# A change to a kernel

A Trainium2 kernel in raw Bass. Each change is traced through the code before it is run; then its result is given, and at the end why.

## The inputs

From the reference program:

~~~python
kernel_name = 'mk_conv_seq_d1_conv_nhwc768_1b4fcf'
_drawn_inputs = setup_inputs
def setup_inputs(seed: int = 0):
    np.random.seed(seed)
    _w = jnp.asarray
    def _rec_inputs():
        import jax
        import jax.numpy as jnp
        _gk = jax.random.key(seed)
        x = -4.65e-05 + 0.9999 * jax.random.normal(jax.random.fold_in(_gk, 1), (4, 128, 128, 768), jnp.float32)
        return x
    x = _rec_inputs()
    def _L0_conv_setup():
        import jax, jax.numpy as jnp
        import numpy as np
        HIDDEN = 768
        NUM_BLOCKS = 8
        BLOCK = HIDDEN // NUM_BLOCKS
        FACTOR = 1
        LAMBDA = 0.01
        SCALE = 0.02
        def _softshrink(v, lam):
            return jnp.sign(v) * jnp.maximum(jnp.abs(v) - lam, 0.0)
        key = jax.random.key(seed)
        k0, k1, k2, k3, k4 = jax.random.split(key, 5)
        B, H, W, C = (4, 128, 128, HIDDEN)
        x = jax.random.normal(k0, (B, H, W, C), dtype=jnp.float32)
        w1 = SCALE * jax.random.normal(k1, (2, NUM_BLOCKS, BLOCK, BLOCK * FACTOR), dtype=jnp.float32)
        b1 = SCALE * jax.random.normal(k2, (2, NUM_BLOCKS, BLOCK * FACTOR), dtype=jnp.float32)
        w2 = SCALE * jax.random.normal(k3, (2, NUM_BLOCKS, BLOCK * FACTOR, BLOCK), dtype=jnp.float32)
        b2 = SCALE * jax.random.normal(k4, (2, NUM_BLOCKS, BLOCK), dtype=jnp.float32)
        return {'x': x, 'w1': w1, 'b1': b1, 'w2': w2, 'b2': b2}
    _L0_conv_all = _L0_conv_setup()
    _L0_conv_in = {k: v for k, v in _L0_conv_all.items() if k in ('w1', 'b1', 'w2', 'b2', )}
    del _L0_conv_all
    return {
        "x": x,
        "L0_conv_w1": _L0_conv_in["w1"],
        "L0_conv_b1": _L0_conv_in["b1"],
        "L0_conv_w2": _L0_conv_in["w2"],
        "L0_conv_b2": _L0_conv_in["b2"],
    }
def setup_inputs(seed=0):
    import zlib
    import numpy as np
    out = dict(_drawn_inputs(seed))
    spreads = {}
    factors = {'L0_conv_b1': 8.0}
    for name, (base, spread) in spreads.items():
        noise = np.random.default_rng([zlib.crc32(name.encode()), seed]).standard_normal(out[name].shape)
        drawn = base * np.exp(spread * noise) if base else spread * noise
        out[name] = jnp.asarray(drawn.astype(out[name].dtype))
    for name, factor in factors.items():
        out[name] = (out[name] * factor).astype(out[name].dtype)
    return out
~~~

## The kernel

This version passes the check below.

~~~python
from contextlib import ExitStack
import numpy as np
import concourse.bass as bass
from concourse import mybir
F32 = mybir.dt.float32
F32R = mybir.dt.float32r
ALU = mybir.AluOpType
ACT = mybir.ActivationFunctionType
IMAGES, SIZE, HIDDEN, BLOCKS = 4, 128, 768, 8
BLOCK = HIDDEN // BLOCKS
UNITS = IMAGES * BLOCKS
HALF = SIZE // 2
LAMBDA = 0.01
FW_EVEN, FW_ODD, FH, IH, FLIP_RE, FLIP_IM, IW_COS, IW_SIN = (slice(SIZE * i, SIZE * (i + 1)) for i in range(8))
STEPS = [(0, HALF)] + [(k, k + 1) for k in range(1, HALF - 1, 2)] + [(HALF - 1,)]
NS = len(STEPS)
FLIP_AT = 6
A_SLOTS = 4
NA = SIZE // A_SLOTS
CHUNK = 4
NQ = BLOCK // CHUNK
RING = 3
LAG = RING - 1
F_SLOTS = [(0, HALF + 1), (HALF + 1, SIZE)]
FQ = len(F_SLOTS)
NF = NQ * FQ
PIECES = [(1, 16), (17, 32), (33, 48), (49, HALF - 1)]
ROWS = [[(0, 17), (112, 128)], [(17, 33), (96, 112)], [(33, 49), (80, 96)], [(49, 80)]]
NP = len(PIECES)
FOLD_ROWS = 8
NFOLD = 2 * NP
NROWS = sum(map(len, ROWS))
A_ORDER = [g for i in range(NA // 2) for g in (i, NA - 1 - i)]
SEGMENTS = [(0, 0, BLOCK, 0, 0), (0, BLOCK, SIZE, 1, 0), (1, 0, HALF, 1, SIZE - BLOCK), (1, HALF, SIZE, 0, 0),
            (2, 0, BLOCK - HALF, 0, HALF), (2, BLOCK - HALF, SIZE, 1, 0)]
W2_COLUMNS = [0, 0, 2 * BLOCK, 4 * BLOCK, 6 * BLOCK, 6 * BLOCK]
NEGATED = [(BLOCK, SIZE, 0), (0, HALF, 2 * BLOCK), (BLOCK - HALF, HALF, 6 * BLOCK), (HALF, SIZE, 6 * BLOCK)]
def constants():
    k = np.arange(SIZE)
    cos = np.cos(2 * np.pi * np.outer(k, k) / SIZE)
    sin = np.sin(2 * np.pi * np.outer(k, k) / SIZE)
    kw = np.arange(1, HALF)
    even = np.zeros((SIZE, SIZE))
    even[:, 0], even[:, 1] = cos[:, 0], cos[:, HALF]
    even[:, 2::2], even[:, 3::2] = cos[:, kw], -sin[:, kw]
    odd = np.zeros((SIZE, SIZE))
    odd[:, 0:-2:2], odd[:, 1:-2:2] = sin[:, kw], cos[:, kw]
    odd[:, -2], odd[:, -1] = cos[:, 0], cos[:, HALF]
    fh = np.concatenate([cos[:HALF + 1], sin[HALF + 1:]])
    fh[[0, HALF]] /= 2
    ih = np.concatenate([cos[:, :HALF + 1], -sin[:, HALF + 1:]], axis=1)
    iw_cos, iw_sin = np.zeros((SIZE, SIZE)), np.zeros((SIZE, SIZE))
    iw_cos[0], iw_cos[1] = cos[0], cos[HALF]
    iw_sin[0], iw_sin[1] = -cos[0], -cos[HALF]
    iw_cos[2::2], iw_cos[3::2] = 2 * cos[kw], -2 * sin[kw]
    iw_sin[2::2], iw_sin[3::2] = -2 * sin[kw], -2 * cos[kw]
    flip = np.eye(SIZE)[(-k) % SIZE]
    scale = 1.0 / SIZE
    parts = [even * scale, odd * scale, fh, ih, (np.eye(SIZE) + flip) / 2, (np.eye(SIZE) - flip) / 2,
             iw_cos * scale, iw_sin * scale]
    return np.concatenate(parts, axis=1).astype(np.float32)
def fourier_mlp(nc, x, w1, b1, w2, b2, dft, out):
    with ExitStack() as ctx:
        def sb(name, shape, dtype=F32):
            return ctx.enter_context(nc.sbuf_tensor(name, shape, dtype))
        def sem(name):
            return ctx.enter_context(nc.semaphore(name))
        xs = [sb(f"x{i}", [SIZE, SIZE, BLOCK]) for i in range(2)]
        spectrum = sb("spectrum", [SIZE, (SIZE + 2) * SIZE])
        U = spectrum[:, :].rearrange("p (j s) -> p j s", s=SIZE)
        mixed = [sb(f"mixed{i}", [SIZE, 2, 2 * BLOCK]) for i in range(2)]
        hidden = [sb(f"hidden{i}", [SIZE, 3, SIZE]) for i in range(2)]
        biased = [sb(f"biased{i}", [SIZE, 4, BLOCK]) for i in range(2)]
        clipped = [sb(f"clipped{i}", [SIZE, 4, BLOCK]) for i in range(2)]
        real_kw = sb("real_kw", [SIZE, 4, BLOCK])
        sums_high, sums_low = (sb(f"sums_{x}", [SIZE, RING, SIZE, CHUNK], F32R) for x in ("high", "low"))
        doubled = sb("doubled", [SIZE, FOLD_ROWS, BLOCK])
        mats = sb("mats", [SIZE, 6 * SIZE])
        iw_high, iw_low = (sb(f"iw_{x}", [SIZE, 2, SIZE], F32R) for x in ("high", "low"))
        w1t = [sb(f"w1t{i}", [BLOCK, 3 * BLOCK]) for i in range(2)]
        w2t = [sb(f"w2t{i}", [SIZE, 8 * BLOCK]) for i in range(2)]
        b1t = [sb(f"b1t{i}", [SIZE, 3]) for i in range(2)]
        b2t = [sb(f"b2t{i}", [SIZE, 4, BLOCK]) for i in range(2)]
        psum = ctx.enter_context(nc.psum_tensor("psum", [SIZE, 8, 512], F32))
        def bank(i, p=SIZE, n=512):
            return psum[0:p, i, 0:n]
        def bank_a(g):
            return bank(4 + g % 4, BLOCK)
        def bank_b(s):
            return bank(s % 2, SIZE, 4 * BLOCK).rearrange("p (k y) -> p k y", k=2)
        def bank_c(s):
            return bank(2 + s % 2, SIZE, 3 * SIZE).rearrange("p (t y) -> p t y", t=3)
        def bank_d(s):
            return bank(4 + s % 2, SIZE, 4 * BLOCK)
        bank_flip = bank(6, SIZE, 2 * BLOCK).rearrange("p (k c) -> p k c", k=2)
        def bank_e(q):
            return bank(4 + q % 4).rearrange("p (c h) -> p h c", h=SIZE)
        def bank_f(q, j):
            lo, hi = F_SLOTS[j]
            return bank(FQ * (q % 2) + j, SIZE, (hi - lo) * CHUNK).rearrange("p (h c) -> p h c", c=CHUNK)
        x_loaded = [[sem(f"x_loaded{i}_{p}") for p in range(NP)] for i in range(2)]
        x_folded = [sem(f"x_folded{i}") for i in range(2)]
        x_stored = [sem(f"x_stored{i}") for i in range(2)]
        w_loaded = [sem(f"w_loaded{i}") for i in range(2)]
        W_LOADS = 1 + 3 * len(SEGMENTS) + 2
        mats_loaded, iw_loaded = sem("mats_loaded"), sem("iw_loaded")
        iw_split = sem("iw_split")
        padding_set = sem("padding_set")
        w_negated = sem("w_negated")
        u_zeroed = sem("u_zeroed")
        a_done, a_copied = sem("a_done"), sem("a_copied")
        b_done, b_copied = sem("b_done"), sem("b_copied")
        c_done, relu_done = sem("c_done"), sem("relu_done")
        d_done, bias_added, clip_done, shrunk = sem("d_done"), sem("bias_added"), sem("clip_done"), sem("shrunk")
        flip_done, flip_copied = sem("flip_done"), sem("flip_copied")
        e_done, high_copied, low_copied = sem("e_done"), sem("high_copied"), sem("low_copied")
        f_done, f_added = sem("f_done"), sem("f_added")
        pool_steps, dve_sums = sem("pool_steps"), sem("dve_sums")
        unfold_even, unfolded = sem("unfold_even"), sem("unfolded")
        block = ctx.enter_context(nc.Block())
        PAIRS = UNITS // 2
        PER_IMAGE = BLOCKS // 2
        def channels(m, par):
            return bass.ds((m % PER_IMAGE) * (2 * BLOCK) + par * BLOCK, BLOCK)
        def pixels(t, m, par):
            return t[m // PER_IMAGE].rearrange("h w c -> w h c")[:, :, channels(m, par)]
        def mirrored(t, lo, hi):
            return t[:, SIZE - hi:SIZE - lo + 1, :][:, ::-1, :]
        def tiles(s):
            return 3 if len(STEPS[s]) == 2 else 2
        @block.sync
        def _(sp):
            def load_x(m, par):
                src = pixels(x, m, par)
                for p, rows in enumerate(ROWS):
                    for lo, hi in rows:
                        sp.dma_start(xs[par][:, lo:hi, :], src[:, lo:hi, :]).then_inc(x_loaded[par][p], 16)
            def load_w(m, par):
                blk = (m % PER_IMAGE) * 2 + par
                def put(dst, src):
                    sp.dma_start(dst, src).then_inc(w_loaded[par], 16)
                put(w1t[par][:, BLOCK:].rearrange("p (r o) -> p r o", r=2), w1[:, blk].rearrange("r i o -> i r o"))
                for (tile, lo, hi, r, c), col in zip(SEGMENTS, W2_COLUMNS):
                    rows = slice(c, c + hi - lo)
                    for half in range(2):
                        put(w2t[par][lo:hi, col + half * BLOCK:col + (half + 1) * BLOCK], w2[half ^ r, blk, rows])
                    with nc.allow_non_contiguous_dma(reason="a bias on each partition"):
                        put(b1t[par][lo:hi, tile:tile + 1], b1[r, blk, rows].unsqueeze(1))
                for k in range(2):
                    put(b2t[par][:, 2 * k:2 * k + 2], b2[:, blk].partition_broadcast(SIZE))
            def store(m, par):
                dst = pixels(out, m, par)
                for i, rows in enumerate(ROWS):
                    sp.wait_ge(unfolded, (m * 2 + par) * NP + (i + 1))
                    for lo, hi in rows:
                        sp.dma_start(dst[:, lo:hi, :], xs[par][:, lo:hi, :]).then_inc(x_stored[par], 16)
            sp.dma_start(mats[:, :], dft[:, 0:6 * SIZE]).then_inc(mats_loaded, 16)
            sp.dma_start(biased[0][:, :, :].rearrange("p a b -> p (a b)")[:, 0:2 * SIZE],
                         dft[:, 6 * SIZE:]).then_inc(iw_loaded, 16)
            load_x(0, 0)
            load_w(0, 0)
            load_x(0, 1)
            load_w(0, 1)
            with sp.Fori(0, PAIRS - 1) as m:
                for par in range(2):
                    store(m, par)
                    sp.wait_ge(x_stored[par], (m + 1) * (16 * NROWS))
                    load_x(m + 1, par)
                    load_w(m + 1, par)
            for par in range(2):
                store(PAIRS - 1, par)
            for par in range(2):
                sp.wait_ge(x_stored[par], PAIRS * 16 * NROWS)
        @block.gpsimd
        def _(pool):
            def fold(m, par):
                t = xs[par]
                steps = (m * 2 + par - 1) * (2 * NFOLD)
                for i in range(NFOLD):
                    lo, hi = i * FOLD_ROWS + 1, min((i + 1) * FOLD_ROWS, HALF - 1)
                    if i % 2 == 0:
                        pool.wait_ge(x_loaded[par][i // 2], (m + 1) * (16 * len(ROWS[i // 2])))
                    up, down, twice = t[:, lo:hi + 1, :], mirrored(t, lo, hi), doubled[:, 0:hi + 1 - lo]
                    if i > 0:
                        pool.wait_ge(x_folded[par], m * NFOLD + i)
                    pool.tensor_tensor(twice, down, down, ALU.add).then_inc(pool_steps, 1)
                    pool.tensor_tensor(up, up, down, ALU.add).then_inc(pool_steps, 1)
                    ends = t[:, 0:1] if i == 0 else t[:, HALF:HALF + 1]
                    if i in (0, NFOLD - 1):
                        pool.tensor_tensor(ends, ends, ends, ALU.add)
                    pool.wait_ge(pool_steps, steps + 2 * (i + 1))
                    pool.tensor_tensor(down, up, twice, ALU.subtract).then_inc(x_folded[par], 1)
            fold(0, 1)
            with pool.Fori(1, PAIRS) as m:
                for par in range(2):
                    pool.wait_ge(x_folded[1 - par], (m + par) * NFOLD)
                    fold(m, par)
        @block.scalar
        def _(act):
            with act.Fori(0, PAIRS) as m:
                for par in range(2):
                    n = m * 2 + par
                    for i, g in enumerate(A_ORDER):
                        act.wait_ge(a_done, n * NA + (i + 1))
                        src = bank_a(i).rearrange("p (s j) -> p j s", s=A_SLOTS)
                        lo = g * A_SLOTS
                        if lo < HALF:
                            last = act.activation(U[0:BLOCK, 0:SIZE, lo:lo + A_SLOTS], src, ACT.Copy)
                        elif lo == HALF:
                            act.activation(U[0:BLOCK, 0:SIZE, lo:lo + 1], src[:, :, 0:1], ACT.Copy)
                            last = act.activation(U[0:BLOCK, 2:SIZE + 2, lo + 1:lo + A_SLOTS], src[:, :, 1:], ACT.Copy)
                        else:
                            last = act.activation(U[0:BLOCK, 2:SIZE + 2, lo:lo + A_SLOTS], src, ACT.Copy)
                        last.then_inc(a_copied, 1)
                    act.wait_ge(w_loaded[par], (m + 1) * W_LOADS * 16)
                    for s in range(NS + 1):
                        if s < NS:
                            k = len(STEPS[s])
                            act.wait_ge(b_done, n * NS + (s + 1))
                            act.activation(mixed[s % 2][:, 0:k], bank_b(s)[:, 0:k], ACT.Copy).then_inc(b_copied, 1)
                        if s > 0:
                            t = s - 1
                            act.wait_ge(c_done, n * NS + (t + 1))
                            for tile in range(tiles(t)):
                                last = act.activation(hidden[t % 2][:, tile], bank_c(t)[:, tile], ACT.Relu,
                                                      bias=b1t[par][:, tile:tile + 1])
                            last.then_inc(relu_done, 1)
                        if s == FLIP_AT + 1:
                            act.wait_ge(flip_done, n + 1)
                            act.activation(U[:, 0:2, 0:BLOCK], bank_flip, ACT.Copy).then_inc(flip_copied, 1)
                    for q in range(NQ):
                        act.wait_ge(e_done, n * NQ + (q + 1))
                        act.activation(sums_high[:, q % RING], bank_e(q), ACT.Copy).then_inc(high_copied, 1)
        @block.vector
        def _(dve):
            for t in w2t:
                dve.memset(t[HALF:SIZE, 2 * BLOCK:4 * BLOCK], 0.0).then_inc(padding_set, 1)
                dve.memset(t[0:HALF, 4 * BLOCK:6 * BLOCK], 0.0).then_inc(padding_set, 1)
            iw = biased[0][:, :, :].rearrange("p a b -> p (a b)")[:, 0:2 * SIZE].rearrange("p (a b) -> p a b", a=2)
            dve.wait_ge(iw_loaded, 16)
            dve.tensor_copy(iw_high[:, :, :], iw).then_inc(iw_split, 1)
            dve.wait_ge(iw_split, 1)
            dve.tensor_tensor(iw_low[:, :, :], iw, iw_high[:, :, :], ALU.subtract).then_inc(iw_split, 1)
            t = xs[0]
            for i, (lo, hi) in enumerate(PIECES):
                up, down = t[:, lo:hi + 1, :], mirrored(t, lo, hi)
                dve.wait_ge(x_loaded[0][i], 16 * len(ROWS[i]))
                dve.tensor_tensor(up, up, down, ALU.add).then_inc(dve_sums, 1)
                ends = t[:, 0:1] if i == 0 else t[:, HALF:HALF + 1]
                if i in (0, NP - 1):
                    dve.tensor_tensor(ends, ends, ends, ALU.add)
                dve.wait_ge(dve_sums, i + 1)
                dve.scalar_tensor_tensor(down, down, -2.0, up, op0=ALU.mult, op1=ALU.add).then_inc(x_folded[0], 2)
            with dve.Fori(0, PAIRS) as m:
                for par in range(2):
                    n = m * 2 + par
                    t = xs[par]
                    dve.memset(U[0:BLOCK, SIZE:SIZE + 2, 0:HALF + 1], 0.0).then_inc(u_zeroed, 1)
                    dve.memset(U[0:BLOCK, 0:2, HALF + 1:SIZE], 0.0).then_inc(u_zeroed, 1)
                    dve.wait_ge(w_loaded[par], (m + 1) * W_LOADS * 16)
                    w1_im = slice(0, BLOCK)
                    dve.tensor_scalar(w1t[par][:, w1_im], w1t[par][:, 2 * BLOCK:], -1.0, None,
                                      ALU.mult).then_inc(w_negated, 1)
                    for lo, hi, col in NEGATED:
                        part = w2t[par][lo:hi, col:col + BLOCK]
                        dve.tensor_scalar(part, part, -1.0, None, ALU.mult).then_inc(w_negated, 1)
                    for s, kws in enumerate(STEPS):
                        rows = 2 * len(kws)
                        v, c = biased[s % 2][:, 0:rows], clipped[s % 2][:, 0:rows]
                        dve.wait_ge(d_done, n * NS + (s + 1))
                        dve.tensor_tensor(v, bank_d(s).rearrange("p (k c) -> p k c", c=BLOCK)[:, 0:rows],
                                          b2t[par][:, 0:rows], ALU.add).then_inc(bias_added, 1)
                        dve.wait_ge(bias_added, n * NS + (s + 1))
                        dve.tensor_scalar(c, v, LAMBDA, -LAMBDA, ALU.min, ALU.max).then_inc(clip_done, 1)
                        dve.wait_ge(clip_done, n * NS + (s + 1))
                        dst = real_kw[:, :, :] if s == 0 else U[:, 2 * kws[0]:2 * kws[0] + rows, 0:BLOCK]
                        dve.tensor_tensor(dst, v, c, ALU.subtract).then_inc(shrunk, 1)
                    for q in range(NQ + LAG):
                        if q < NQ:
                            dve.wait_ge(high_copied, n * NQ + (q + 1))
                            dve.tensor_tensor(sums_low[:, q % RING], bank_e(q), sums_high[:, q % RING],
                                              ALU.subtract).then_inc(low_copied, 1)
                        if q >= LAG:
                            c = (q - LAG) * CHUNK
                            for j, (lo, hi) in enumerate(F_SLOTS):
                                dve.wait_ge(f_done, n * NF + ((q - LAG) * FQ + (j + 1)))
                                part = t[:, lo:hi, c:c + CHUNK]
                                dve.scalar_tensor_tensor(part, part, 0.5, bank_f(q - LAG, j), op0=ALU.mult,
                                                         op1=ALU.add).then_inc(f_added, 1)
                    dve.wait_ge(f_added, n * NF + NF)
                    for lo, hi in PIECES:
                        dve.tensor_tensor(t[:, lo:hi + 1, :], t[:, lo:hi + 1, :], mirrored(t, lo, hi),
                                          ALU.add).then_inc(unfold_even, 1)
                    for i, (lo, hi) in enumerate(PIECES):
                        dve.wait_ge(unfold_even, n * NP + (i + 1))
                        dve.scalar_tensor_tensor(mirrored(t, lo, hi), mirrored(t, lo, hi), -2.0, t[:, lo:hi + 1, :],
                                                 op0=ALU.mult, op1=ALU.add).then_inc(unfolded, 1)
        @block.tensor
        def _(pe):
            def mat(columns):
                return mats[:, columns]
            def stage_a(m, par, n):
                for at, g in enumerate(A_ORDER):
                    if at % (NA // NP) == 0:
                        pe.wait_ge(x_folded[par], m * NFOLD + 2 * (at // (NA // NP) + 1))
                    if at >= 4:
                        pe.wait_ge(a_copied, n * NA + (at - 3))
                    for i in range(A_SLOTS):
                        slot = g * A_SLOTS + i
                        last = pe.matmul(bank_a(at)[:, i * SIZE:(i + 1) * SIZE], xs[par][:, slot, :],
                                         mat(FW_EVEN if slot <= HALF else FW_ODD), start=True, stop=True)
                    last.then_inc(a_done, 1)
            def stage_b(par, n, s):
                if s == 0:
                    pe.wait_ge(w_negated, (n + 1) * (1 + len(NEGATED)))
                    pe.wait_ge(u_zeroed, n * 2 + 2)
                    pe.wait_ge(a_copied, n * NA + NA)
                    pe.wait_ge(f_added, n * NF)
                if s >= 2:
                    pe.wait_ge(b_copied, n * NS + (s - 1))
                for k, kw in enumerate(STEPS[s]):
                    re, im = (kw // HALF, SIZE + kw // HALF) if kw % HALF == 0 else (2 * kw, 2 * kw + 1)
                    pe.matmul(bank_b(s)[:, k], U[0:BLOCK, re], w1t[par][:, BLOCK:], start=True, stop=False)
                    last = pe.matmul(bank_b(s)[:, k], U[0:BLOCK, im], w1t[par][:, :2 * BLOCK], start=False, stop=True)
                last.then_inc(b_done, 1)
            def stage_c(n, s):
                pe.wait_ge(b_copied, n * NS + (s + 1))
                if s >= 2:
                    pe.wait_ge(relu_done, n * NS + (s - 1))
                flat = mixed[s % 2][:, :, :].rearrange("p k y -> p (k y)")
                for tile in range(tiles(s)):
                    last = pe.matmul(bank_c(s)[:, tile], flat[:, tile * SIZE:(tile + 1) * SIZE], mat(FH),
                                     start=True, stop=True)
                last.then_inc(c_done, 1)
            def stage_d(par, n, s):
                pe.wait_ge(relu_done, n * NS + (s + 1))
                if s >= 2:
                    pe.wait_ge(bias_added, n * NS + (s - 1))
                one, both = 2 * BLOCK, len(STEPS[s]) * 2 * BLOCK
                h, w, sums_d = hidden[s % 2], w2t[par], bank_d(s)
                pe.matmul(sums_d[:, 0:both], h[:, 1], w[:, one:one + both], start=True, stop=False)
                last = pe.matmul(sums_d[:, 0:one], h[:, 0], w[:, 0:one], start=False, stop=both == one)
                if both > one:
                    last = pe.matmul(sums_d[:, one:both], h[:, 2], w[:, 3 * one:], start=False, stop=True)
                last.then_inc(d_done, 1)
            def flip(n):
                pe.wait_ge(shrunk, n * NS + 1)
                pe.matmul(bank_flip, mat(FLIP_RE), real_kw[:, 0::2], start=True, stop=False)
                pe.matmul(bank_flip, mat(FLIP_IM), real_kw[:, 1::2], start=False, stop=True).then_inc(flip_done, 1)
            def stage_e(n, q):
                if q == 0:
                    pe.wait_ge(shrunk, n * NS + NS)
                    pe.wait_ge(flip_copied, n + 1)
                if q >= 4:
                    pe.wait_ge(low_copied, n * NQ + (q - 3))
                for i in range(CHUNK):
                    last = pe.matmul(bank_e(q)[:, :, i], U[:, 0:SIZE, q * CHUNK + i], mat(IH), start=True, stop=True)
                last.then_inc(e_done, 1)
            def stage_f(n, q):
                pe.wait_ge(low_copied, n * NQ + (q + 1))
                for j, (lo, hi) in enumerate(F_SLOTS):
                    if q >= 2:
                        pe.wait_ge(f_added, n * NF + ((q - 2) * FQ + (j + 1)))
                    high, low = sums_high[:, q % RING, lo:hi], sums_low[:, q % RING, lo:hi]
                    pe.matmul(bank_f(q, j), iw_high[:, j], high, start=True, stop=False)
                    pe.matmul(bank_f(q, j), iw_high[:, j], low, start=False, stop=False)
                    pe.matmul(bank_f(q, j), iw_low[:, j], high, start=False, stop=True).then_inc(f_done, 1)
            pe.wait_ge(iw_split, 2)
            pe.wait_ge(mats_loaded, 16)
            pe.wait_ge(padding_set, 2 * len(w2t))
            with pe.Fori(0, PAIRS) as m:
                for par in range(2):
                    n = m * 2 + par
                    stage_a(m, par, n)
                    for s in range(NS + 2):
                        if s < NS:
                            stage_b(par, n, s)
                        if 1 <= s <= NS:
                            stage_c(n, s - 1)
                        if s >= 2:
                            stage_d(par, n, s - 2)
                        if s == FLIP_AT:
                            flip(n)
                    for q in range(NQ + LAG):
                        if q < NQ:
                            stage_e(n, q)
                        if q >= LAG:
                            stage_f(n, q - LAG)
INPUTS = ["x", "L0_conv_w1", "L0_conv_b1", "L0_conv_w2", "L0_conv_b2"]
def kernel(**inputs):
    import concourse.bacc as bacc
    from concourse.bass_utils import run_bass_kernel_spmd
    nc = bacc.Bacc("TRN2", target_bir_lowering=False, num_devices=1)
    arrays = {name: np.ascontiguousarray(inputs[name]) for name in INPUTS}
    arrays["dft"] = constants()
    args = [nc.dram_tensor(name, a.shape, F32, kind="ExternalInput").ap() for name, a in arrays.items()]
    out = nc.dram_tensor("out", arrays["x"].shape, F32, kind="ExternalOutput").ap()
    fourier_mlp(nc, *args, out)
    result = run_bass_kernel_spmd(nc, [arrays], core_ids=[0])
    return result.results[0]["out"]
~~~

## The check

Each version is built for the chip and then run in the instruction-level simulator with its race detector on. The run must end, and the outputs must be finite and agree with the reference within bounds. A version can fail by a data race, a semaphore race, a deadlock, NaN or inf, wrong values, a read of memory that it has not written, or a refusal by the build. The simulator fills memory that was never written with NaN and refuses most reads of bytes that still belong to an earlier tile.

## Change 1, to the kernel above

~~~diff
--- before.py
+++ after.py
@@ -14,7 +14,6 @@
 FW_EVEN, FW_ODD, FH, IH, FLIP_RE, FLIP_IM, IW_COS, IW_SIN = (slice(SIZE * i, SIZE * (i + 1)) for i in range(8))
 STEPS = [(0, HALF)] + [(k, k + 1) for k in range(1, HALF - 1, 2)] + [(HALF - 1,)]
 NS = len(STEPS)
-FLIP_AT = 6
 A_SLOTS = 4
 NA = SIZE // A_SLOTS
 CHUNK = 4
@@ -33,8 +32,8 @@
 A_ORDER = [g for i in range(NA // 2) for g in (i, NA - 1 - i)]
 SEGMENTS = [(0, 0, BLOCK, 0, 0), (0, BLOCK, SIZE, 1, 0), (1, 0, HALF, 1, SIZE - BLOCK), (1, HALF, SIZE, 0, 0),
             (2, 0, BLOCK - HALF, 0, HALF), (2, BLOCK - HALF, SIZE, 1, 0)]
-W2_COLUMNS = [0, 0, 2 * BLOCK, 4 * BLOCK, 6 * BLOCK, 6 * BLOCK]
-NEGATED = [(BLOCK, SIZE, 0), (0, HALF, 2 * BLOCK), (BLOCK - HALF, HALF, 6 * BLOCK), (HALF, SIZE, 6 * BLOCK)]
+W2_COLUMNS = [tile * 2 * BLOCK for tile, *_ in SEGMENTS]
+NEGATED = [(BLOCK, SIZE, 0), (0, HALF, 2 * BLOCK), (BLOCK - HALF, HALF, 4 * BLOCK), (HALF, SIZE, 4 * BLOCK)]
 def constants():
     k = np.arange(SIZE)
     cos = np.cos(2 * np.pi * np.outer(k, k) / SIZE)
@@ -69,7 +68,9 @@
         spectrum = sb("spectrum", [SIZE, (SIZE + 2) * SIZE])
         U = spectrum[:, :].rearrange("p (j s) -> p j s", s=SIZE)
         mixed = [sb(f"mixed{i}", [SIZE, 2, 2 * BLOCK]) for i in range(2)]
-        hidden = [sb(f"hidden{i}", [SIZE, 3, SIZE]) for i in range(2)]
+        hidden = [sb(f"hidden{i}", [SIZE, 2, SIZE]) for i in range(2)]
+        hidden_high, hidden_low = ([sb(f"hidden_{x}{i}", [SIZE, SIZE], F32R) for i in range(2)] for x in ("high", "low"))
+        relu1 = [sb(f"relu1_{i}", [SIZE, SIZE]) for i in range(2)]
         biased = [sb(f"biased{i}", [SIZE, 4, BLOCK]) for i in range(2)]
         clipped = [sb(f"clipped{i}", [SIZE, 4, BLOCK]) for i in range(2)]
         real_kw = sb("real_kw", [SIZE, 4, BLOCK])
@@ -78,14 +79,16 @@
         mats = sb("mats", [SIZE, 6 * SIZE])
         iw_high, iw_low = (sb(f"iw_{x}", [SIZE, 2, SIZE], F32R) for x in ("high", "low"))
         w1t = [sb(f"w1t{i}", [BLOCK, 3 * BLOCK]) for i in range(2)]
-        w2t = [sb(f"w2t{i}", [SIZE, 8 * BLOCK]) for i in range(2)]
+        w2t = [sb(f"w2t{i}", [SIZE, 6 * BLOCK]) for i in range(2)]
+        w2_high, w2_low = (sb(f"w2_{x}", [SIZE, 4 * BLOCK], F32R) for x in ("high", "low"))
         b1t = [sb(f"b1t{i}", [SIZE, 3]) for i in range(2)]
-        b2t = [sb(f"b2t{i}", [SIZE, 4, BLOCK]) for i in range(2)]
+        b2t = [sb(f"b2t{i}", [SIZE, 2, BLOCK]) for i in range(2)]
         psum = ctx.enter_context(nc.psum_tensor("psum", [SIZE, 8, 512], F32))
         def bank(i, p=SIZE, n=512):
             return psum[0:p, i, 0:n]
-        def bank_a(g):
-            return bank(4 + g % 4, BLOCK)
+        AHEAD = 2
+        def bank_a(par, at):
+            return bank(2 + at if par == 1 and at < AHEAD else 4 + at % 4, BLOCK)
         def bank_b(s):
             return bank(s % 2, SIZE, 4 * BLOCK).rearrange("p (k y) -> p k y", k=2)
         def bank_c(s):
@@ -95,18 +98,20 @@
         bank_flip = bank(6, SIZE, 2 * BLOCK).rearrange("p (k c) -> p k c", k=2)
         def bank_e(q):
             return bank(4 + q % 4).rearrange("p (c h) -> p h c", h=SIZE)
-        def bank_f(q, j):
+        F_TURNS = [1, 2]
+        def bank_f(par, q, j):
             lo, hi = F_SLOTS[j]
-            return bank(FQ * (q % 2) + j, SIZE, (hi - lo) * CHUNK).rearrange("p (h c) -> p h c", c=CHUNK)
+            return bank(FQ * (q % F_TURNS[par]) + j, SIZE, (hi - lo) * CHUNK).rearrange("p (h c) -> p h c", c=CHUNK)
         x_loaded = [[sem(f"x_loaded{i}_{p}") for p in range(NP)] for i in range(2)]
         x_folded = [sem(f"x_folded{i}") for i in range(2)]
         x_stored = [sem(f"x_stored{i}") for i in range(2)]
         w_loaded = [sem(f"w_loaded{i}") for i in range(2)]
-        W_LOADS = 1 + 3 * len(SEGMENTS) + 2
+        W_LOADS = 1 + 3 * len(SEGMENTS) + 1
         mats_loaded, iw_loaded = sem("mats_loaded"), sem("iw_loaded")
         iw_split = sem("iw_split")
         padding_set = sem("padding_set")
-        w_negated = sem("w_negated")
+        w_negated, w2_split = sem("w_negated"), sem("w2_split")
+        relu1_done, low_done = sem("relu1_done"), sem("low_done")
         u_zeroed = sem("u_zeroed")
         a_done, a_copied = sem("a_done"), sem("a_copied")
         b_done, b_copied = sem("b_done"), sem("b_copied")
@@ -146,8 +151,7 @@
                         put(w2t[par][lo:hi, col + half * BLOCK:col + (half + 1) * BLOCK], w2[half ^ r, blk, rows])
                     with nc.allow_non_contiguous_dma(reason="a bias on each partition"):
                         put(b1t[par][lo:hi, tile:tile + 1], b1[r, blk, rows].unsqueeze(1))
-                for k in range(2):
-                    put(b2t[par][:, 2 * k:2 * k + 2], b2[:, blk].partition_broadcast(SIZE))
+                put(b2t[par][:, :, :], b2[:, blk].partition_broadcast(SIZE))
             def store(m, par):
                 dst = pixels(out, m, par)
                 for i, rows in enumerate(ROWS):
@@ -202,7 +206,7 @@
                     n = m * 2 + par
                     for i, g in enumerate(A_ORDER):
                         act.wait_ge(a_done, n * NA + (i + 1))
-                        src = bank_a(i).rearrange("p (s j) -> p j s", s=A_SLOTS)
+                        src = bank_a(par, i).rearrange("p (s j) -> p j s", s=A_SLOTS)
                         lo = g * A_SLOTS
                         if lo < HALF:
                             last = act.activation(U[0:BLOCK, 0:SIZE, lo:lo + A_SLOTS], src, ACT.Copy)
@@ -221,21 +225,21 @@
                         if s > 0:
                             t = s - 1
                             act.wait_ge(c_done, n * NS + (t + 1))
+                            parts = [hidden[t % 2][:, 0], hidden_high[t % 2][:, :], hidden[t % 2][:, 1]]
                             for tile in range(tiles(t)):
-                                last = act.activation(hidden[t % 2][:, tile], bank_c(t)[:, tile], ACT.Relu,
+                                last = act.activation(parts[tile], bank_c(t)[:, tile], ACT.Relu,
                                                       bias=b1t[par][:, tile:tile + 1])
                             last.then_inc(relu_done, 1)
-                        if s == FLIP_AT + 1:
-                            act.wait_ge(flip_done, n + 1)
-                            act.activation(U[:, 0:2, 0:BLOCK], bank_flip, ACT.Copy).then_inc(flip_copied, 1)
+                    act.wait_ge(flip_done, n + 1)
+                    act.activation(U[:, 0:2, 0:BLOCK], bank_flip, ACT.Copy).then_inc(flip_copied, 1)
                     for q in range(NQ):
                         act.wait_ge(e_done, n * NQ + (q + 1))
                         act.activation(sums_high[:, q % RING], bank_e(q), ACT.Copy).then_inc(high_copied, 1)
         @block.vector
         def _(dve):
-            for t in w2t:
-                dve.memset(t[HALF:SIZE, 2 * BLOCK:4 * BLOCK], 0.0).then_inc(padding_set, 1)
-                dve.memset(t[0:HALF, 4 * BLOCK:6 * BLOCK], 0.0).then_inc(padding_set, 1)
+            for t in (w2_high, w2_low):
+                dve.memset(t[HALF:SIZE, 0:2 * BLOCK], 0.0).then_inc(padding_set, 1)
+                dve.memset(t[0:HALF, 2 * BLOCK:], 0.0).then_inc(padding_set, 1)
             iw = biased[0][:, :, :].rearrange("p a b -> p (a b)")[:, 0:2 * SIZE].rearrange("p (a b) -> p a b", a=2)
             dve.wait_ge(iw_loaded, 16)
             dve.tensor_copy(iw_high[:, :, :], iw).then_inc(iw_split, 1)
@@ -254,7 +258,7 @@
             with dve.Fori(0, PAIRS) as m:
                 for par in range(2):
                     n = m * 2 + par
-                    t = xs[par]
+                    x_unit = xs[par]
                     dve.memset(U[0:BLOCK, SIZE:SIZE + 2, 0:HALF + 1], 0.0).then_inc(u_zeroed, 1)
                     dve.memset(U[0:BLOCK, 0:2, HALF + 1:SIZE], 0.0).then_inc(u_zeroed, 1)
                     dve.wait_ge(w_loaded[par], (m + 1) * W_LOADS * 16)
@@ -264,17 +268,39 @@
                     for lo, hi, col in NEGATED:
                         part = w2t[par][lo:hi, col:col + BLOCK]
                         dve.tensor_scalar(part, part, -1.0, None, ALU.mult).then_inc(w_negated, 1)
-                    for s, kws in enumerate(STEPS):
-                        rows = 2 * len(kws)
-                        v, c = biased[s % 2][:, 0:rows], clipped[s % 2][:, 0:rows]
-                        dve.wait_ge(d_done, n * NS + (s + 1))
-                        dve.tensor_tensor(v, bank_d(s).rearrange("p (k c) -> p k c", c=BLOCK)[:, 0:rows],
-                                          b2t[par][:, 0:rows], ALU.add).then_inc(bias_added, 1)
-                        dve.wait_ge(bias_added, n * NS + (s + 1))
-                        dve.tensor_scalar(c, v, LAMBDA, -LAMBDA, ALU.min, ALU.max).then_inc(clip_done, 1)
-                        dve.wait_ge(clip_done, n * NS + (s + 1))
-                        dst = real_kw[:, :, :] if s == 0 else U[:, 2 * kws[0]:2 * kws[0] + rows, 0:BLOCK]
-                        dve.tensor_tensor(dst, v, c, ALU.subtract).then_inc(shrunk, 1)
+                    dve.wait_ge(w_negated, (n + 1) * (1 + len(NEGATED)))
+                    halves = [(slice(0, HALF), slice(0, 2 * BLOCK)), (slice(HALF, SIZE), slice(2 * BLOCK, 4 * BLOCK))]
+                    for rows, cols in halves:
+                        dve.tensor_copy(w2_high[rows, cols], w2t[par][rows, 2 * BLOCK:4 * BLOCK]).then_inc(w2_split, 1)
+                    dve.wait_ge(w2_split, n * 4 + 2)
+                    for rows, cols in halves:
+                        dve.tensor_tensor(w2_low[rows, cols], w2t[par][rows, 2 * BLOCK:4 * BLOCK], w2_high[rows, cols],
+                                          ALU.subtract).then_inc(w2_split, 1)
+                    for s in range(NS + 1):
+                        if s < NS:
+                            dve.wait_ge(c_done, n * NS + (s + 1))
+                            dve.tensor_scalar(relu1[s % 2][:, :], bank_c(s)[:, 1], b1t[par][:, 1:2], 0.0,
+                                              ALU.add, ALU.max).then_inc(relu1_done, 1)
+                            dve.wait_ge(relu1_done, n * NS + (s + 1))
+                            dve.wait_ge(relu_done, n * NS + (s + 1))
+                            dve.tensor_tensor(hidden_low[s % 2][:, :], relu1[s % 2][:, :], hidden_high[s % 2][:, :],
+                                              ALU.subtract).then_inc(low_done, 1)
+                        if s > 0:
+                            t, kws = s - 1, STEPS[s - 1]
+                            rows = 2 * len(kws)
+                            v, c = biased[t % 2][:, 0:rows], clipped[t % 2][:, 0:rows]
+                            pairs = "p (k r) c -> p k r c"
+                            dve.wait_ge(d_done, n * NS + (t + 1))
+                            dve.tensor_tensor(
+                                v.rearrange(pairs, r=2),
+                                bank_d(t).rearrange("p (k r c) -> p k r c", r=2, c=BLOCK)[:, 0:len(kws)],
+                                b2t[par][:, :, :].unsqueeze(1).broadcast_to([SIZE, len(kws), 2, BLOCK]),
+                                ALU.add).then_inc(bias_added, 1)
+                            dve.wait_ge(bias_added, n * NS + (t + 1))
+                            dve.tensor_scalar(c, v, LAMBDA, -LAMBDA, ALU.min, ALU.max).then_inc(clip_done, 1)
+                            dve.wait_ge(clip_done, n * NS + (t + 1))
+                            dst = real_kw[:, :, :] if t == 0 else U[:, 2 * kws[0]:2 * kws[0] + rows, 0:BLOCK]
+                            dve.tensor_tensor(dst, v, c, ALU.subtract).then_inc(shrunk, 1)
                     for q in range(NQ + LAG):
                         if q < NQ:
                             dve.wait_ge(high_copied, n * NQ + (q + 1))
@@ -284,30 +310,30 @@
                             c = (q - LAG) * CHUNK
                             for j, (lo, hi) in enumerate(F_SLOTS):
                                 dve.wait_ge(f_done, n * NF + ((q - LAG) * FQ + (j + 1)))
-                                part = t[:, lo:hi, c:c + CHUNK]
-                                dve.scalar_tensor_tensor(part, part, 0.5, bank_f(q - LAG, j), op0=ALU.mult,
+                                part = x_unit[:, lo:hi, c:c + CHUNK]
+                                dve.scalar_tensor_tensor(part, part, 0.5, bank_f(par, q - LAG, j), op0=ALU.mult,
                                                          op1=ALU.add).then_inc(f_added, 1)
                     dve.wait_ge(f_added, n * NF + NF)
                     for lo, hi in PIECES:
-                        dve.tensor_tensor(t[:, lo:hi + 1, :], t[:, lo:hi + 1, :], mirrored(t, lo, hi),
+                        dve.tensor_tensor(x_unit[:, lo:hi + 1, :], x_unit[:, lo:hi + 1, :], mirrored(x_unit, lo, hi),
                                           ALU.add).then_inc(unfold_even, 1)
                     for i, (lo, hi) in enumerate(PIECES):
                         dve.wait_ge(unfold_even, n * NP + (i + 1))
-                        dve.scalar_tensor_tensor(mirrored(t, lo, hi), mirrored(t, lo, hi), -2.0, t[:, lo:hi + 1, :],
+                        dve.scalar_tensor_tensor(mirrored(x_unit, lo, hi), mirrored(x_unit, lo, hi), -2.0, x_unit[:, lo:hi + 1, :],
                                                  op0=ALU.mult, op1=ALU.add).then_inc(unfolded, 1)
         @block.tensor
         def _(pe):
             def mat(columns):
                 return mats[:, columns]
-            def stage_a(m, par, n):
-                for at, g in enumerate(A_ORDER):
+            def stage_a(m, par, n, first, end):
+                for at, g in list(enumerate(A_ORDER))[first:end]:
                     if at % (NA // NP) == 0:
                         pe.wait_ge(x_folded[par], m * NFOLD + 2 * (at // (NA // NP) + 1))
                     if at >= 4:
                         pe.wait_ge(a_copied, n * NA + (at - 3))
                     for i in range(A_SLOTS):
                         slot = g * A_SLOTS + i
-                        last = pe.matmul(bank_a(at)[:, i * SIZE:(i + 1) * SIZE], xs[par][:, slot, :],
+                        last = pe.matmul(bank_a(par, at)[:, i * SIZE:(i + 1) * SIZE], xs[par][:, slot, :],
                                          mat(FW_EVEN if slot <= HALF else FW_ODD), start=True, stop=True)
                     last.then_inc(a_done, 1)
             def stage_b(par, n, s):
@@ -327,21 +353,27 @@
                 pe.wait_ge(b_copied, n * NS + (s + 1))
                 if s >= 2:
                     pe.wait_ge(relu_done, n * NS + (s - 1))
+                    pe.wait_ge(relu1_done, n * NS + (s - 1))
                 flat = mixed[s % 2][:, :, :].rearrange("p k y -> p (k y)")
                 for tile in range(tiles(s)):
                     last = pe.matmul(bank_c(s)[:, tile], flat[:, tile * SIZE:(tile + 1) * SIZE], mat(FH),
                                      start=True, stop=True)
                 last.then_inc(c_done, 1)
             def stage_d(par, n, s):
+                if s == 0:
+                    pe.wait_ge(w2_split, n * 4 + 4)
                 pe.wait_ge(relu_done, n * NS + (s + 1))
+                pe.wait_ge(low_done, n * NS + (s + 1))
                 if s >= 2:
                     pe.wait_ge(bias_added, n * NS + (s - 1))
                 one, both = 2 * BLOCK, len(STEPS[s]) * 2 * BLOCK
-                h, w, sums_d = hidden[s % 2], w2t[par], bank_d(s)
-                pe.matmul(sums_d[:, 0:both], h[:, 1], w[:, one:one + both], start=True, stop=False)
+                h, high, low, w, sums_d = hidden[s % 2], hidden_high[s % 2], hidden_low[s % 2], w2t[par], bank_d(s)
+                pe.matmul(sums_d[:, 0:both], high[:, :], w2_high[:, 0:both], start=True, stop=False)
+                pe.matmul(sums_d[:, 0:both], low[:, :], w2_high[:, 0:both], start=False, stop=False)
+                pe.matmul(sums_d[:, 0:both], high[:, :], w2_low[:, 0:both], start=False, stop=False)
                 last = pe.matmul(sums_d[:, 0:one], h[:, 0], w[:, 0:one], start=False, stop=both == one)
                 if both > one:
-                    last = pe.matmul(sums_d[:, one:both], h[:, 2], w[:, 3 * one:], start=False, stop=True)
+                    last = pe.matmul(sums_d[:, one:both], h[:, 1], w[:, 2 * one:], start=False, stop=True)
                 last.then_inc(d_done, 1)
             def flip(n):
                 pe.wait_ge(shrunk, n * NS + 1)
@@ -356,22 +388,22 @@
                 for i in range(CHUNK):
                     last = pe.matmul(bank_e(q)[:, :, i], U[:, 0:SIZE, q * CHUNK + i], mat(IH), start=True, stop=True)
                 last.then_inc(e_done, 1)
-            def stage_f(n, q):
+            def stage_f(par, n, q):
                 pe.wait_ge(low_copied, n * NQ + (q + 1))
                 for j, (lo, hi) in enumerate(F_SLOTS):
-                    if q >= 2:
-                        pe.wait_ge(f_added, n * NF + ((q - 2) * FQ + (j + 1)))
+                    if q >= F_TURNS[par]:
+                        pe.wait_ge(f_added, n * NF + ((q - F_TURNS[par]) * FQ + (j + 1)))
                     high, low = sums_high[:, q % RING, lo:hi], sums_low[:, q % RING, lo:hi]
-                    pe.matmul(bank_f(q, j), iw_high[:, j], high, start=True, stop=False)
-                    pe.matmul(bank_f(q, j), iw_high[:, j], low, start=False, stop=False)
-                    pe.matmul(bank_f(q, j), iw_low[:, j], high, start=False, stop=True).then_inc(f_done, 1)
+                    pe.matmul(bank_f(par, q, j), iw_high[:, j], high, start=True, stop=False)
+                    pe.matmul(bank_f(par, q, j), iw_high[:, j], low, start=False, stop=False)
+                    pe.matmul(bank_f(par, q, j), iw_low[:, j], high, start=False, stop=True).then_inc(f_done, 1)
             pe.wait_ge(iw_split, 2)
             pe.wait_ge(mats_loaded, 16)
-            pe.wait_ge(padding_set, 2 * len(w2t))
+            pe.wait_ge(padding_set, 4)
             with pe.Fori(0, PAIRS) as m:
                 for par in range(2):
                     n = m * 2 + par
-                    stage_a(m, par, n)
+                    stage_a(m, par, n, AHEAD * par, NA)
                     for s in range(NS + 2):
                         if s < NS:
                             stage_b(par, n, s)
@@ -379,13 +411,14 @@
                             stage_c(n, s - 1)
                         if s >= 2:
                             stage_d(par, n, s - 2)
-                        if s == FLIP_AT:
-                            flip(n)
+                    flip(n)
+                    if par == 0:
+                        stage_a(m, 1, n + 1, 0, AHEAD)
                     for q in range(NQ + LAG):
                         if q < NQ:
                             stage_e(n, q)
                         if q >= LAG:
-                            stage_f(n, q - LAG)
+                            stage_f(par, n, q - LAG)
 INPUTS = ["x", "L0_conv_w1", "L0_conv_b1", "L0_conv_w2", "L0_conv_b2"]
 def kernel(**inputs):
     import concourse.bacc as bacc
~~~

### Trace

1. The diff in order:
- `FLIP_AT` is removed.
- `W2_COLUMNS` and `NEGATED` move tile 2 from column 6*BLOCK to 4*BLOCK.
- `hidden` shrinks to 2 tiles. `hidden_high`, `hidden_low`, `relu1`, `w2_high` and `w2_low` are new.
- `w2t` becomes 6*BLOCK wide and `b2t` 2 rows.
- `bank_a` takes banks 2 and 3 for par 1, at < 2. `bank_f` uses `F_TURNS`.
- `W_LOADS` loses 1 and b2 is loaded once. Semaphores `w2_split`, `relu1_done` and `low_done` are new.
- ACT writes tile 1 to `hidden_high`, and its flip copy moves to the end.
- DVE pads and splits w2, computes `relu1` and `hidden_low`, and adds b2 by broadcast. `x_unit` replaces `t`.
- PE splits `stage_a`, gates C on `relu1_done`, runs three F32R matmuls in D, and moves the flip. F waits by `F_TURNS`.

2. Space, in bytes per partition: xs 98304, spectrum 66560 (164864); mixed 3072 (167936); hidden 2048, high/low 2048, relu1 1024 (173056); biased and clipped 6144 (179200); real_kw 1536 (180736); sums 12288 (193024); doubled and mats 6144 (199168); iw 2048 (201216); w1t 2304 (203520); w2t 4608 (208128); w2_high/low 3072 (211200); b1t 24, b2t 1536 (212760). The Trainium skill's SBUF page gives 224 - 16 = about 208 KiB. The total is just under it, and still under if each b1t is padded to 32.

3. Does the weight layout still match the hidden tiles? The flat mixed columns are tile 0 = re0 and im0[0:32], tile 1 = im0[32:96] and re1[0:64], tile 2 = re1[64:96] and im1. `W2_COLUMNS` becomes 0,0,192,192,384,384. `w2_high` rows 0:64 go to columns 0:192 (first kw) and rows 64:128 to 192:384 (second kw), with zeros elsewhere. `w[:, 2 * one:]` is 384:576, tile 2, and `h[:, 1]` holds tile 2 by `parts`. The imaginary rows negated are 96:128, 0:64, 32:64 and 64:128, applied before the split through `dve.wait_ge(w_negated, (n + 1) * (1 + len(NEGATED)))`, 5 per unit. The values agree.

4. Last step, s = 32 (NS = 33): both = 192. Rows 64:128 of `w2_high[:, 0:192]` are zero, so stale but finite mixed slot 0, k = 1 contributes nothing. The start=True matmul covers 0:both, and the following ones accumulate on disjoint or equal columns. Each F32R matmul pairs F32R operands. high*high + low*high + high*low drops only the low*low term.

5. `W_LOADS`: 1 + 18 + 1 = 20, and `load_w` issues 1 + 6*3 + 1 = 20. The b2 broadcast reads [P, k, 2, 96] against `bank_d` viewed as k, r, c; sizes match for len(kws) of 1 and 2.

6. w2 split counts: two copies bring n*4+2 and two subtractions n*4+4. D at s=0 waits n*4+4. Rewriting the shared `w2_high` in unit n+1 follows DVE's f_done waits of unit n, which PE signals after all D. `padding_set` receives 4. The memsets write F32R tiles; the Trainium skill does not say whether a memset may name that dtype, so some build risk remains.

7. Reuse of the hidden slots. `hidden_low[s%2]` at s=2 overwrites D(0)'s operand; DVE waited d_done for 0 in its iteration 1. `hidden_high[0]` at t=2: ACT waits c_done 3. PE issues D(0) in iteration 2 and C(2) in iteration 3, and matmuls complete in program order, so D(0) is done. D(0) had waited low_done 1, so DVE's read is done too. At t=32 the same holds with D(30).

8. Can the DVE/PE chain lock? DVE iteration s needs c_done s+1 and relu_done s+1, then d_done s. PE runs C(s) and D(s-1) in iteration s+1, and D(s-1) needs low_done s from DVE iteration s-1. C(s) needs counts s-1. No cycle appears.

9. Early stage A: `stage_a(m, 1, n + 1, 0, AHEAD)` writes banks 2 and 3. Their last readers are the relus of steps 31 and 32, and D(32) waited relu_done and low_done 33. Its x_folded[1] wait of m*8+2 needs loads that follow unit (m-1,1), not unit (m,0). Slots 0..3 and 124..127 lie in the first two folds. ACT consumes the banks only after its 24 E copies, so U is not overwritten under E. The rest begins at at=2 in bank 6, last used by E(22), whose low_copied is waited on by F. C of the next unit comes after a_copied.

10. F for par 0 uses banks 0 and 1, each turn waiting for f_added of q-1. At q=1 it waits n*48+1, which DVE grants after F(0). Par 1 uses banks 0..3 with turns of 2; q=0 and 1 find B and C drained. The next `stage_b` waits f_added n*NF.

11. The flip at the end: bank 6 is free until E(2), and `stage_e` at q=0 waits flip_copied n+1. ACT waits flip_done after its step loop. That is consistent.

12. New reader of `bank_c`. ACT: `act.wait_ge(c_done, n * NS + (t + 1))`, then `act.activation(parts[tile], bank_c(t)[:, tile], ACT.Relu, ...)` for two or three tiles. DVE: `dve.wait_ge(c_done, n * NS + (s + 1))`, then `dve.tensor_scalar(relu1[s % 2][:, :], bank_c(s)[:, 1], ...)`. Does anything hold one until the other finishes? For s=0 both wake on c_done 1 and read bank 2, partitions 0..127. DVE's `dve.wait_ge(relu_done, ...)` stands after its PSUM read, and ACT never waits on relu1_done. At s=1 it is bank 3, at s=32 bank 2 again. The PSUM page counts ScalarE read with VectorE read in one bank and quadrant as a collision, even on disjoint columns, with wrong data returned. The older E path differs: DVE's read there waits `high_copied`. This pair remains unordered.

13. Ranking: the addresses, counts and slot reuse all close. The simultaneous ACT and DVE reads of bank 2 at the first C step are the fault met first, repeated in every step. Two uncertainties stay: whether the detector reports read against read, and whether an F32R memset builds. The forecast is a PSUM bank conflict.

Verdict before the run: it fails with a data race (chance of passing: 42 in 100).

### Result

The version was refused by the build.

~~~text
AssertionError: memset: ap has dtype dt.float32r, which MEMSET cannot write (the compiler back end fails NEFF generation with NCC_IXCG864, an ISA check); memset a float32 bitcast of the access pattern instead, ap.bitcast(dt.float32), which fills it with the constant's float32 bits (a float32r matmul truncates the low 12 mantissa bits of whatever the tile holds)
  line 431, in kernel: fourier_mlp(nc, *args, out)
  line 238, in fourier_mlp: @block.vector
  line 241, in _: dve.memset(t[HALF:SIZE, 0:2 * BLOCK], 0.0).then_inc(padding_set, 1)
~~~

## Trying a fix

Step 6 named this risk: both `padding_set` memsets write `w2_high` and `w2_low`, declared F32R. The message stops at the first, `t[HALF:SIZE, 0:2 * BLOCK]`; the second, `t[0:HALF, 2 * BLOCK:]`, has the same slip. Both need float32 views of the same bytes.

~~~diff
--- before.py
+++ after.py
@@ -239,6 +239,6 @@
         def _(dve):
             for t in (w2_high, w2_low):
-                dve.memset(t[HALF:SIZE, 0:2 * BLOCK], 0.0).then_inc(padding_set, 1)
-                dve.memset(t[0:HALF, 2 * BLOCK:], 0.0).then_inc(padding_set, 1)
+                dve.memset(t[HALF:SIZE, 0:2 * BLOCK].bitcast(F32), 0.0).then_inc(padding_set, 1)
+                dve.memset(t[0:HALF, 2 * BLOCK:].bitcast(F32), 0.0).then_inc(padding_set, 1)
             iw = biased[0][:, :, :].rearrange("p a b -> p (a b)")[:, 0:2 * SIZE].rearrange("p (a b) -> p a b", a=2)
             dve.wait_ge(iw_loaded, 16)
~~~

The float32 views keep shape and address, and zero has the same bits in both dtypes, so the padding, the four increments and the space total stay as they were. Later lines were not reached by the build: the four-dimensional b2 broadcast may be refused. The unordered ACT and DVE reads of `bank_c` from step 12 also remain; they count only if the check reports a read against a read. A pass is somewhat likelier than not. Chance of passing: 64 in 100.

The patched version failed with a data race.

~~~text
PsumBankConflict: PSUM bank conflict (core 0): Activation READ(psum) and the earlier DVE READ(psum) both use PSUM bank 2, partitions 0-31, and nothing orders them: the earlier instruction is DVE instruction #28 and engine Activation is only synchronized with DVE instructions through #23. Two engines may not access one 2048-byte PSUM bank within the same 32-partition quadrant at the same time, reads included and whether or not their bytes overlap (here partitions 0-127 on DVE and 0-127 on Activation): the bank is one single-ported RAM per partition and the hardware does not arbitrate. On trn2 the NEFF runs to completion and NRT reports TRAINIUM_NC_ERROR_TYPE_PSUM_COLLISION (NRT_EXEC_COMPLETED_WITH_ERR, code 1004), a colliding read can return corrupted data and a colliding Activation or DVE write is mostly dropped; measured for every pairing of a PE write, an Activation read or write and a DVE read or write in one block, clean across quadrants and across banks. Order the two with a semaphore wait, or put them on different banks. (neuron-cc's scheduler fences such pairs, in a pass conco
~~~

### A second try, on top of the first

The build refusal is gone, and the race it hid now shows. Bank 2 is `bank_c(0)`. After `c_done` reaches 1, ACT's Relu activations read it into `parts[tile]`, and DVE's `tensor_scalar` reads `bank_c(s)[:, 1]` into `relu1`. Both cover partitions 0-127, and the message's quadrant 0-31 is one of the four shared. DVE waits for `relu_done` only after that read, and ACT never waits for `relu1_done`, so the two reads are unordered. The change's new `relu1` read set this off; step 12 traced it. One reader must finish before the other starts. Placing DVE's existing `relu_done` wait ahead of its read supplies that for every step without a new semaphore. The reverse pair is covered: `stage_c` waits for `relu1_done` before it reuses the bank. The end of the message is cut off.

~~~diff
--- before.py
+++ after.py
@@ -280,8 +280,8 @@
                         if s < NS:
                             dve.wait_ge(c_done, n * NS + (s + 1))
+                            dve.wait_ge(relu_done, n * NS + (s + 1))
                             dve.tensor_scalar(relu1[s % 2][:, :], bank_c(s)[:, 1], b1t[par][:, 1:2], 0.0,
                                               ALU.add, ALU.max).then_inc(relu1_done, 1)
                             dve.wait_ge(relu1_done, n * NS + (s + 1))
-                            dve.wait_ge(relu_done, n * NS + (s + 1))
                             dve.tensor_tensor(hidden_low[s % 2][:, :], relu1[s % 2][:, :], hidden_high[s % 2][:, :],
                                               ALU.subtract).then_inc(low_done, 1)
~~~

`relu_done` rises with the last Relu of a step, so DVE enters the bank after every ACT read of it. ACT's Relu for step s waits on nothing from DVE's iteration s, so the earlier wait adds no cycle, and no count or tile size changes. The early stage A banks, the flip bank and the F turns look ordered on recount. What remains is that values and later units have not yet been compared, including the F32R splits. Chance of passing: 85 in 100.

The patched version passed the check.

The run confirms both patches within the check; the patched version was not run on a chip. The last patch cures the race: every tile's Relu now ends before DVE reads the bank. It gives up only the overlap of `relu1` with those Relus and leaves DVE's `c_done` wait redundant. "`stage_c` waits for `relu1_done`" holds only under `if s >= 2`; a unit's first two steps rest on the earlier unit's `stage_d` waits.

## Why change 1 failed

The message gives the deciding rule: a memset may not name float32r. A refusal while the Vector block is traced comes before any wait or bank is examined. Before the change the loop padded `w2t`, which takes the default `dtype=F32`.

The second fault falls under the PSUM page of the Trainium skill: two engines may not share a bank and quadrant at once, reads included. Earlier, ACT alone read `bank_c`.

On a chip. The build refuses this version, so no program exists and nothing reaches a chip.

The trace in hindsight. Step 6 saw that "The memsets write F32R tiles" and left "some build risk"; step 13 then ranked that below a bank conflict, as "the fault met first". A build refusal precedes any simulated event, so even an uncertain one had to be weighed as the earlier failure. The printed code held a hint: every F32R tile of the passing kernel is written by `activation`, `tensor_copy` or `tensor_tensor`, and never by `memset`, so this pairing of instruction and dtype was new. That showed the place, though the rule itself is known from the message.

Step 12 named a second fault, and it was real. Once the memsets built, the check reported that pair of reads, which also settles step 13's doubt whether the detector reports read against read. The patched version, with the wait moved, passes.

The totals of step 2, 212760 bytes against about 208 KiB, recount correctly.

To carry over. When a change adds float32r tiles or retypes tiles to float32r, list every instruction that writes them, memsets included, and check that each may write that dtype before tracing any schedule. A memset of zero passes the builder through a float32 bitcast. When a change adds a second engine that reads a PSUM bank in the same 32-partition quadrant, order the two readers as well, or move one to another bank or quadrant.
